# A change to a kernel

A Trainium2 kernel in raw Bass. Each change is traced through the code before it is run; then its result is given, and at the end why.

## The inputs

From the reference program:

~~~python
kernel_name = 'mk_adaln_d1_jaxref_r4_48d38d'
~~~

The reference program's inputs, by name, type and shape:

~~~text
L0_attn_x: float32 [4, 1024, 256]
L0_attn_w_qkv: float32 [768, 256]
L0_attn_b_qkv: float32 [768]
L0_attn_w_o: float32 [256, 256]
L0_attn_b_o: float32 [256]
L0_ffn_gate_weight: float32 [32, 256]
L0_ffn_e_score_correction_bias: float32 [32]
L0_ffn_experts_gate_up: float32 [32, 256, 256]
L0_ffn_experts_down: float32 [32, 256, 128]
L0_ffn_shared_gate_w: float32 [256, 256]
L0_ffn_shared_up_w: float32 [256, 256]
L0_ffn_shared_down_w: float32 [256, 256]
L0_c: float32 [4, 256]
L0_wmod: float32 [256, 1536]
~~~

## The kernel

This version passes the check below. Parts that the changes do not touch are left out, as marked.

~~~python
import itertools
from contextlib import ExitStack
import concourse.bass as bass
from concourse import mybir
from concourse.alu_op_type import AluOpType as ALU
ACT = mybir.ActivationFunctionType
F32 = mybir.dt.float32
BF16 = mybir.dt.bfloat16
I32 = mybir.dt.int32
AX = mybir.AxisListType
P = 128
B, S, D = 4, 1024, 256
H, HD = 16, 16
# ... lines 14 to 17 left out
CPB = S // CH
LN_EPS = 1e-5
HG = 4
NG = H // HG
KT = S // P
HALF = P // 2
TERMS = 3
QROWS = TERMS * HD
# ... lines 26 to 28 left out
E, TOPK = 32, 6
# ... lines 30 to 34 left out
WORD = 4
EBITS = 5
TILES = -(-((T * TOPK + E * (HALF - 1)) // HALF) // 2)
MIXED = E // 2
WHOLE = TILES - MIXED
CAP = T + P
LIST_ROWS = E * CAP + E * P
# ... lines 42 to 69 left out
SURE = 104
class Env:
    pass
def wait(eng, sem, value):
    if not isinstance(value, int) or value > 0:
        eng.wait_ge(sem, value)
class Chain:
    def __init__(self, eng, sem, base=0):
        self.eng, self.sem, self.count, self.links = eng, sem, base, 0
    def link(self, instruction):
# ... lines 80 to 82 left out
        self.eng.wait_ge(self.sem, self.count)
# ... lines 84 to 86 left out
    def ready(self):
        self.eng.wait_ge(self.sem, self.count)
# ... lines 89 to 105 left out
def load_group(sp, env, b, g, first=0, end=LOADS):
    n = 0
    for r in range(TERMS):
        for q_or_k, (rows, parts) in enumerate((((env.qa, env.qb), Q_PART), ((env.ka, env.kb), K_PART))):
            for x in range(2):
                for to, part in zip(rows, parts):
                    at = HALF * x + HD * r
                    of = ((g % 2) * HG + x * (HG // 2)) * HD
                    if first <= n < end:
                        sp.dma_start(
                            to[g][at:at + HD],
                            env.qk_parts[q_or_k, part[r], b, g // 2, of:of + HG // 2 * HD, :]
                            .rearrange("(h d) t -> d h t", d=HD)).then_inc(env.loaded[g], 16)
                    n += 1
    if first <= n < end:
# ... lines 121 to 123 left out
def projection_phase(nc, env):
# ... lines 125 to 130 left out
    with ExitStack() as ctx:
# ... lines 132 to 151 left out
        psT = ctx.enter_context(nc.psum_tensor("psT", [P, KC, CH], F32))
        psQK = ctx.enter_context(nc.psum_tensor("psQK", [P, QKT, CH], F32))
# ... lines 154 to 169 left out
        def _(sp):
# ... lines 171 to 173 left out
            def store(c):
                b, u = divmod(c, CPB)
# ... lines 176 to 199 left out
            at = QROWS
            sp.wait_ge(env.key_ones, 1)
            sp.dma_start(env.ka[0][HALF + at:HALF + at + 1], env.ka[0][at + 8:at + 9]).then_inc(ones_in, 16)
            for h in range(1, NG):
                sp.dma_start(env.ka[h][at:at + HALF + 1:HALF], env.ka[0][at + 8:at + 10]).then_inc(ones_in, 16)
# ... lines 205 to 344 left out
        def _(act):
# ... lines 346 to 357 left out
            def first(c, j):
# ... lines 359 to 364 left out
            def second(c, j):
# ... lines 366 to 371 left out
            def chunk(c):
                first(c, 0)
                second(c, 0)
                first(c, 1)
# ... lines 376 to 380 left out
                second(c, 1)
                if c + 2 < NCH:
                    deviation(c + 2)
                first(c, 2)
                first(c, 3)
                second(c, 2)
                second(c, 3)
# ... lines 388 to 397 left out
        def _(pe):
# ... lines 399 to 419 left out
            def modulation():
                pe.wait_ge(scalar_ok, 1)
                pe.wait_ge(wmod_c_in, 16)
                for n in range(2):
                    for m in range(KC):
                        for k in range(KC):
                            at = (n * KC + m) * B
                            last = nc.tensor.matmul(psQK[:, 0, at:at + B],
                                                    wmod_c[:, k, n * D + m * P:n * D + m * P + P], scT[:, k],
                                                    start=(k == 0), stop=(k == KC - 1))
                last.then_inc(product_ok, 1)
            def rows_modulation():
                pe.wait_ge(wmod_r_in, 16)
                pe.wait_ge(modulated, KC * NCH)
                for k in range(KC):
                    for n in range(4):
                        last = nc.tensor.matmul(psT[row_of[n], 0, 0:D], scT[:, k], wmod_r[:, k, n * D:(n + 1) * D],
                                                start=(k == 0), stop=(k == KC - 1))
                last.then_inc(product_ok, 1)
# ... lines 439 to 464 left out
class Ring:
    def __init__(self, pieces, total):
# ... lines 467 to 476 left out
        for step in range(STEPS * B * NG):
            c, w = divmod(step, WINDOW)
# ... lines 479 to 486 left out
def project_half(pe, env, c, half, to):
    if half == 0:
# ... lines 489 to 491 left out
    for i in range(TPC // 2):
        at = (half * TPC // 2 + i) * P
        for m in range(KC):
            mm = env.nc.tensor.matmul(out[:, i], env.vals[:, m, at:at + P], env.wo_g[:, m], start=(m == 0),
# ... lines 496 to 511 left out
def place(pe, env, c, to):
# ... lines 513 to 522 left out
def turned_out(act, env, c, k, of):
# ... lines 524 to 526 left out
    env.nc.scalar.activation(env.h2T_of(c)[:, k], of, ACT.Copy).then_inc(env.h2T_ok, 1)
def half_scores(act, env, c, of):
    act.wait_ge(env.gated, c + 1)
    wait(act, env.bent_turned, c)
    env.nc.scalar.activation(env.bent[:], of[:, 0:TPC * E], ACT.Tanh, scale=0.5).then_inc(env.bent_ok, 1)
def route_part(dve, env, chain, c, d, of):
# ... lines 533 to 541 left out
    def largest(of, width, top=env.top):
        for i in range(TPC):
            ins = v.max(top[:, i], of[:, i, 0:width])
        return ins
    def strike(of, keys, left):
        for i in range(TPC):
            ins = v.match_replace(left[:, i], keys[:, i], of[:, i], STRUCK)
        return ins
    if c < LAST and (d == VALUES or 56 <= d < 70 or d in (100, 104, 107, 109, 117, 118)):
        pass
# ... lines 552 to 558 left out
    elif d in (48, 52):
        half = (d - 48) // 4
        dve.wait_ge(env.projected, 2 * c + half + 1)
        dve.wait_ge(env.biased, c + 1)
        pair = slice(half * TPC // 2, (half + 1) * TPC // 2)
        v.tensor_tensor(env.x2[:, TPC * c + 2 * half:TPC * c + 2 * half + 2], of.rearrange("p (i d) -> p i d", i=2),
# ... lines 565 to 597 left out
    elif 61 <= d < 61 + 3 * ROUNDS:
        n, part = divmod(d - 61, 3)
# ... lines 600 to 647 left out
    elif c < LAST and d == 116:
        dve.wait_ge(env.placed, c + 1)
        wait(dve, env.placed_read, c)
        v.tensor_tensor(env.slot[:], of[:, 0:TPC * E].rearrange("p (i e) -> p i e", i=TPC),
                        bc(env.following[:, c % 2].unsqueeze(1), TPC, E), ALU.add).then_inc(env.picked, 1)
        v.tensor_tensor(env.following[:, (c + 1) % 2], of[:, TPC * E:(TPC + 1) * E], env.following[:, c % 2], ALU.add
# ... lines 654 to 710 left out
    elif d == 116:
        dve.wait_ge(env.placed, c + 1)
        wait(dve, env.placed_read, c)
        then(v.tensor_tensor(env.slot[:], of[:, 0:TPC * E].rearrange("p (i e) -> p i e", i=TPC),
                             bc(env.following[:, c % 2].unsqueeze(1), TPC, E), ALU.add))
        v.tensor_tensor(env.following[:, (c + 1) % 2], of[:, TPC * E:(TPC + 1) * E], env.following[:, c % 2], ALU.add
# ... lines 717 to 727 left out
def attention_phase(nc, env, block):
# ... lines 729 to 735 left out
    with ExitStack() as ctx:
# ... lines 737 to 766 left out
        def piece_at(n):
            n, x = divmod(n, 2)
            n, kh = divmod(n, 2)
            n, qt = divmod(n, KT // QH)
            qh, h = divmod(n, PAIRS)
            return x, h, qh, qt, kh
        def chunk_at(step):
            c, w = divmod(step, WINDOW)
# ... lines 775 to 784 left out
        def pieces_for(step):
            return divmod(4 * (step + AHEAD + KT), PIECES)
        @block.sync
        def _(sp):
# ... lines 789 to 791 left out
            def load_max(k):
                group, qh = divmod(k, QH)
# ... lines 794 to 801 left out
            def store(group):
                b, g = divmod(group, NG)
                sp.wait_ge(o_read, QH * (group + 1))
                for j in range(HG):
                    at = 2 * HD * j
                    sp.dma_start(env.den_d[b, g, j], o_sb[at + HD:at + HD + 1]).then_inc(den_stored, 16)
                for j in range(HG):
                    at = 2 * HD * j
                    sp.dma_start(env.o_d[b, g * HG + j].rearrange("m d r a -> d m (r a)"),
                                 o_sb[at:at + HD].rearrange("d (m r) a -> d m (r a)", m=KC)).then_inc(o_stored, 16)
# ... lines 812 to 814 left out
            def store_inverse(group):
                b, g = divmod(group, NG)
                sp.wait_ge(divided, group + 1)
                u, half = divmod(g, NG // CPB)
                sp.dma_start(env.inv_d[b, u, :, half * HG:(half + 1) * HG].rearrange("r j a -> j r a"), inverse[:]
# ... lines 820 to 823 left out
            def load_values(c, to, of):
                b, u = divmod(c, CPB)
                for m in range(KC):
                    sp.dma_start(
                        to[:, m].rearrange("p (h a) -> p h a", h=H // CPB),
                        of[b, u * H // CPB:(u + 1) * H // CPB].rearrange("h m d r a -> m (d r) h a")[m]
                        ).then_inc(env.vals_in, 16)
            def load_inverse(c):
                b, u = divmod(c, CPB)
# ... lines 833 to 848 left out
            def load_constants():
                for to, of in ((env.wo, env.woT), (env.gate_w, env.gateT), (env.wsg, env.wsgT), (env.wsd, env.wsdT)):
                    sp.dma_start(to[:], of.rearrange("(k p) n -> p k n", p=P)).then_inc(const_in, 16)
# ... lines 852 to 868 left out
            for group in range(NGR):
                c = group // 2 - 1
                if group:
                    finish_values(group - 1)
                    b, g = divmod(group - 1, NG)
# ... lines 874 to 893 left out
        def _(pool):
# ... lines 895 to 925 left out
            for k in range(WORD):
                g.memset(env.shift_w[:, k:k + 1], float(1 << (EBITS * k))).then_inc(env.consts, 1)
            g.memset(env.second[:], float(MIXED)).then_inc(env.consts, 1)
# ... lines 929 to 931 left out
            g.affine_select(out=env.second[:], in_=env.second[:], compare_op=ALU.is_gt, fill=0.0,
                            base=P + 2 - WORD - TILES, pattern=[[1, WORD]], channel_multiplier=1).then_inc(env.consts, 1)
            pool.wait_ge(env.consts, CONSTS - 1)
            g.tensor_tensor(env.tile_no[:, 1], env.tile_no[:, 1], env.second[:], ALU.subtract).then_inc(env.consts, 1)
# ... lines 936 to 1070 left out
        def _(dve):
# ... lines 1072 to 1119 left out
            for step in range(-AHEAD, ALL):
                group, first = pieces_for(step)
                for n in range(4):
                    beside(step, n)
                    if group < NGR:
                        piece_maximum(group, first + n)
                if group < NGR and (first + 4) % HALF_PIECES == 0:
                    finish(QH * group + first // HALF_PIECES)
            env.divide_last = lambda: divide(NGR - 1)
        @block.scalar
        def _(act):
# ... lines 1131 to 1147 left out
            for step in range(ALL):
# ... lines 1149 to 1155 left out
                group, s = divmod(step, STEPS)
# ... lines 1157 to 1162 left out
        def _(pe):
            def bank_free(user):
# ... lines 1165 to 1168 left out
                if before is None:
# ... lines 1170 to 1191 left out
            def scores(step, g, s, pair):
                wait(pe, exp_ok, 2 * (step - 1) + pair + 1)
                qh, kt = s // KT, s % KT
                for q, k, rows in ((qa, ka, QROWS + 1), (qb, kb, QROWS)):
                    for x in (0, 1) if pair == 0 else (1, 0):
                        part = slice(HALF * x, HALF * x + rows)
                        mm = nc.tensor.matmul(psE[:, pair, x], k[g][part, pair, kt * P:(kt + 1) * P],
                                              q[g][part, pair, qh * 512:(qh + 1) * 512], start=(q is qa),
                                              stop=(q is qb))
                mm.then_inc(scored, 1)
            def weighted_values(step):
                group, s = divmod(step, STEPS)
# ... lines 1204 to 1207 left out
                for h in range(HG):
                    x, pair = divmod(h, PAIRS)
# ... lines 1210 to 1212 left out
            def route_products(step):
# ... lines 1214 to 1224 left out
                elif w == PLACE:
                    place(pe, env, c, to)
# ... lines 1227 to 1230 left out
            for step in range(ALL):
                group, s = divmod(step, STEPS)
# ... lines 1233 to 1235 left out
                to, first = pieces_for(step)
                if to < NGR and first == 0:
                    pe.wait_ge(loaded[to % NG], 16 * LOADS * (to // NG + 1))
                scores(step, g, s, 0)
                if to < NGR:
                    piece(to, first)
                scores(step, g, s, 1)
                if to < NGR:
                    piece(to, first + 1)
                at_once = step >= WINDOW and step % WINDOW == GATE
                if at_once and to < NGR:
                    piece(to, first + 2)
# ... lines 1248 to 1251 left out
                elif to < NGR:
                    piece(to, first + 2)
                if to < NGR:
                    piece(to, first + 3)
# ... lines 1256 to 1258 left out
def load_gate_up(sp, env, first, end):
    sp.dma_start(env.gu_w[:, first:end], env.guT[first:end].rearrange("e (k p) n -> p e k n", p=P)).then_inc(env.gu_in, 16)
def numbers_in(eng, regs, of, top):
    eng.reg_load(regs, of)
    return [eng.snap(reg, min_val=0, max_val=top) for reg in regs]
def pad(eng, env, end):
    eng.dma_start(env.lists[bass.ds(end, HALF)], env.pad_row[0:HALF]).then_inc(env.pads_out, 16)
def scatter_chunk(nc, env, c, first=0, end=TPC * TOPK):
    for n in range(first, end):
        i, j = divmod(n, TOPK)
        nc.gpsimd.indirect_dma_start(
            env.lists[:, :], bass.IndirectOffsetOnAxis(ap=env.slot6_of(c)[:, i, j:j + 1], axis=0),
            env.rows_of(c)[:, i, :], None).then_inc(env.scattered[c % CPB], 16)
def closing_phase(nc, env, block):
# ... lines 1273 to 1278 left out
    with ExitStack() as ctx:
# ... lines 1280 to 1288 left out
        begun = env.chosen[:, 0:2]
# ... lines 1290 to 1304 left out
        env.kept = env.bent[:, 0:WORD + 1]
# ... lines 1306 to 1321 left out
        def _(sp):
# ... lines 1323 to 1325 left out
            for e in range(0, E, DOWN_PART):
                sp.dma_start(env.down_w[:, e:e + DOWN_PART], env.downT[e:e + DOWN_PART].rearrange("e p n -> p e n")
# ... lines 1328 to 1333 left out
        def _(act):
# ... lines 1335 to 1358 left out
            for half in range(2):
                act.dma_start(tiles[0:1, half * P:min((half + 1) * P, WHOLE)], table[0:min(P, WHOLE - half * P), half]
# ... lines 1361 to 1365 left out
        def _(dve):
# ... lines 1367 to 1388 left out
            def part(d, of=None):
                route_part(dve, env, steps, LAST, d, of)
# ... lines 1391 to 1403 left out
            def sure_tiles():
# ... lines 1405 to 1410 left out
                link(v.tensor_scalar(sure_cum[:], sure_cum[:], float(SURE), None, ALU.min))
# ... lines 1412 to 1415 left out
                v.tensor_scalar(tile_w[:], env.tile_no[:], float(SURE), -float(E), ALU.is_ge, ALU.mult)
# ... lines 1417 to 1458 left out
            link(v.tensor_tensor_scan(need_cum[:], env.ones_e[:], need_f[:], float(SURE), ALU.mult, ALU.add))
            v.tensor_tensor(total[:], need_cum[:], need_f[:], ALU.subtract)
            link(passed(past_rest, need_cum))
            link(v.tensor_tensor(begun, bc(total[:].unsqueeze(1), 2, E), bc(env.tile_no[:, :, WORD - 1:WORD], 2, E),
# ... lines 1463 to 1465 left out
            link(v.tensor_tensor(begun, past_rest[:, :, WORD - 1], begun, ALU.subtract))
            v.tensor_tensor(tile_e[:], tile_e[:], tile_w[:], ALU.add)
            link(v.tensor_tensor(rest_n[:, :, 1], begun, bc(sure[:].unsqueeze(1), 2, E), ALU.mult))
# ... lines 1469 to 1477 left out
            v.tensor_copy(env.kept[:, 0:WORD], tile_e[:, 1])
            link(v.tensor_copy(env.kept[:, WORD:WORD + 1], tile_r[:, 1:2]))
# ... lines 1480 to 1486 left out
        def _(pe):
            t_ = nc.tensor
            def shared_in(n, m, side):
# ... lines 1490 to 1494 left out
                done, kind = divmod(2 * (SC * n + m) + side - BANKS, 2)
# ... lines 1496 to 1525 left out
            for half in range(2):
                project_half(pe, env, LAST, half, psT[:, half])
# ... lines 1528 to 1541 left out
            place(pe, env, LAST, psGP[:])
# ... lines 1543 to 1548 left out
def expert_phase(nc, env, block):
    DEEP = 8
    HALVES = DEEP // 2
# ... lines 1552 to 1556 left out
    SPAIRS = SURE // 2
    ROUND = SURE // DEEP
    STEPS = TILES + 3
    UPPER = slice(WHOLE - P, P)
    ROWS = P - UPPER.start
    with ExitStack() as ctx:
        def sb(name, shape, dt=F32):
            return ctx.enter_context(nc.sbuf_tensor(name, shape, dt))
        gu_w = env.gu_w
        down_w = env.down_w
        place = env.wo_g[0:1].rearrange("o k d -> o (k d)").bitcast(I32).rearrange("o (t n) -> o t n", n=2)
        even = place.rearrange("o (p j) n -> o p (j n)", j=2)
# ... lines 1569 to 1574 left out
        weights = env.h2T[:]
# ... lines 1576 to 1581 left out
        (weights_ok, x_done, x_ok, dest_ok, gu_done, silu_ok, act_ok, a_done, a_ok, y_done, y_ok,
         marked) = (env.sem("ex_" + n) for n in (
            "weights_ok", "x_done", "x_ok", "dest_ok", "gu_done", "silu_ok", "act_ok", "a_done", "a_ok",
            "y_done", "y_ok", "marked"))
        rows_in, scattered = ([env.sem(f"ex_{n}{u}") for u in range(DEEP)] for n in ("rows_in", "scattered"))
        down_ok, mixed_ok = env.sem("ex_down_ok"), env.sem("ex_mixed_ok")
        downs = xT[:, :, D:2 * D]
        small = env.bent[UPPER]
        kept_e, kept_r = small[:, 0:WORD], small[:, WORD:WORD + 1]
        slot_no, half_e, half_w = (small[:, WORD * n:WORD * (n + 1)] for n in range(2, 5))
        half_r, whole_c, whole_r = (small[:, WORD * 5 + n:WORD * 5 + n + 1] for n in range(3))
        mixed_table = small[:, WORD * 6:WORD * 6 + 2].bitcast(I32)
        half_at, half_f, half_cum, half_now = (env.sfc[UPPER, n] for n in range(4))
        half_past = env.rank[UPPER]
        need_i, half_i = (env.unmasked[UPPER, n, 0:E].bitcast(I32) for n in range(2))
        env.landed = scattered
        env.x_ok, env.act_ok, env.a_ok, env.y_ok = x_ok, act_ok, a_ok, y_ok
        env.x_done, env.dest_ok = x_done, dest_ok
        def over_pairs(eng, pairs):
            for p in range(HALVES):
                pairs(p, p)
            with eng.Fori(1, ROUND) as i:
                for v in range(HALVES):
                    pairs(HALVES * i + v, v)
        def over_tiles(eng, body, passing):
            for u in range(DEEP):
                body(SURE + u, u)
                if u < 2:
                    passing(u)
            eng.wait_ge(env.table_out, 16 * 3)
            with eng.Fori(ROUND + 1, WHOLE // DEEP) as i:
                for u in range(DEEP):
                    body(DEEP * i + u, u)
            for s in range(WHOLE, STEPS):
                body(s, s % DEEP)
        def mixed(t):
            return isinstance(t, int) and t >= WHOLE
        def parts(t):
            return [slice(0, HALF), slice(HALF, P)] if mixed(t) else [slice(0, P)]
        def exists(t):
# ... lines 1622 to 1629 stand in the diff
            singly = 16 * ROUND * (u % 2)
            if mixed(t):
                eng.wait_ge(rows_in[u], 16 * (WHOLE // DEEP + 2 * ((t - WHOLE) // DEEP + 1)) - singly)
            elif isinstance(t, int):
                eng.wait_ge(rows_in[u], 16 * (t // DEEP + 1) - singly)
            else:
                eng.wait_ge(rows_in[u], (t - u) * (16 // DEEP) + 16 - singly)
        def wait_pair_rows(eng, p, v):
# ... lines 1638 to 1670 stand in the diff
            half_at = [sp.alloc_register(f"half_at{n}") for n in range(DEEP)]
            pad_at = [sp.alloc_register(f"pad_at{n}") for n in range(FIRST_PADS)]
            def pad_ends(first, n):
                return numbers_in(sp, pad_at[:n], env.pad_slot[0:1, bass.ds(first, n)], LIST_ROWS - HALF)
            def pair_of_tiles(t, u, row):
                wait(sp, x_done, t - DEEP + 2)
                wait(sp, dest_ok, t - DEEP + 2)
                sp.dma_start(pair_rows[u // 2], env.lists[bass.ds(row, 2 * P)].rearrange("(j p) n -> p j n", p=P)
                             ).then_inc(rows_in[u], 16)
            def pairs_of_round(i, pads=()):
                first = numbers_in(sp, at[:HALVES], even[0:1, bass.ds(HALVES * i, HALVES), 0], LIST_ROWS - 2 * P)
                for v in range(HALVES):
                    if isinstance(i, int) and i == 0 and 2 * v == TPC:
                        sp.wait_ge(env.closing_gu_done, 2 * 2 * (env.closing_chunks - 1))
                    pair_of_tiles(DEEP * i + 2 * v, 2 * v, first[v])
                    if v < len(pads):
                        pad(sp, env, pads[v])
            def tile(t, u, row):
                sp.wait_ge(x_done, t - DEEP + 1)
                sp.wait_ge(dest_ok, t - DEEP + 1)
                sp.dma_start(rows[u], env.lists[bass.ds(row, P)]).then_inc(rows_in[u], 16)
            def half_tiles(t, u, *both):
                sp.wait_ge(x_done, t - DEEP + 1)
                sp.wait_ge(dest_ok, t - DEEP + 1)
                for half, row in enumerate(both):
                    sp.dma_start(rows[u][half * HALF:(half + 1) * HALF], env.lists[bass.ds(row, HALF)]
                                 ).then_inc(rows_in[u], 16)
            sp.wait_ge(env.pads_known, 1)
            for end in pad_ends(0, FIRST_PADS):
                pad(sp, env, end)
            sp.wait_ge(env.table_out, 16 * 2)
            for u in range(CPB):
                sp.wait_ge(env.scattered[u], 16 * TPC * TOPK * ((LAST - u + CPB - 1) // CPB))
            pairs_of_round(0)
            for end in pad_ends(FIRST_PADS, ODD_PADS):
                pad(sp, env, end)
            with sp.Fori(1, 1 + PAD_ROUNDS) as i:
                pairs_of_round(i, pad_ends(PADS * i + (FIRST_PADS + ODD_PADS - PADS), PADS))
            with sp.Fori(1 + PAD_ROUNDS, ROUND) as i:
                pairs_of_round(i)
            sp.wait_ge(mixed_ok, 1)
            sp.dma_start(place[0:1, WHOLE:2 * P], mixed_table).then_inc(env.table_out, 16)
            sp.wait_ge(marked, 1)
            with sp.Fori(ROUND, WHOLE // DEEP) as i:
                first = numbers_in(sp, at, place[0:1, bass.ds(DEEP * i, DEEP), 0], LIST_ROWS - P)
                for u in range(DEEP):
                    tile(DEEP * i + u, u, first[u])
            sp.wait_ge(env.table_out, 16 * 3)
            for t in range(WHOLE, TILES, DEEP):
                first = numbers_in(sp, at, place[0:1, t:t + DEEP, 0], LIST_ROWS - HALF)
                second = numbers_in(sp, half_at, place[0:1, t + MIXED:t + MIXED + DEEP, 0], LIST_ROWS - HALF)
                for u in range(DEEP):
# ... lines 1723 to 1729 stand in the diff
                for j in range(2):
                    for k in range(KC):
                        mm = nc.tensor.transpose(psX[:, v % 2, (2 * k + j) * P:(2 * k + j + 1) * P],
                                                 rows[2 * v + j][:, k * P:(k + 1) * P], env.ident[:])
                mm.then_inc(x_done, 2)
            def gate_up_pair(p, n):
                if isinstance(p, int) and p == 1:
                    pe.wait_ge(env.y_read, env.closing_chunks)
                pe.wait_ge(x_ok, 2 * p + 2)
                pe.wait_ge(weights_ok, p + 1)
                wait(pe, act_ok, 2 * p - 2)
                for side in range(2):
                    for k in range(KC):
                        mm = nc.tensor.matmul(
                            psGU[:, n, side * 2 * P:(side + 1) * 2 * P],
                            weights[:, n, (2 * k + side) * INTER:(2 * k + side + 1) * INTER],
                            xT[:, n, k * 2 * P:(k + 1) * 2 * P], start=(k == 0), stop=(k == KC - 1))
                mm.then_inc(gu_done, 2)
            def down_pair(p, n, e):
                pe.wait_ge(act_ok, 2 * p + 2)
                for j in range(2):
                    wait(pe, y_ok, 2 * p + j - 1)
                    nc.tensor.matmul(psY[:, j, 0:D], act_e[:, n, j * P:(j + 1) * P],
                                     down_w[:, bass.ds(e, 1)].rearrange("p o n -> p (o n)"),
# ... lines 1754 to 1785 stand in the diff
                    for k in range(KC):
                        mm = nc.tensor.transpose(psX[:, u % 2, k * P:(k + 1) * P], rows[u][:, k * P:(k + 1) * P],
                                                 env.ident[:])
# ... lines 1789 to 1795 stand in the diff
                        pe.wait_ge(weights_ok, SPAIRS + t - WHOLE)
                    for k in range(KC):
                        for part in parts(t - 1):
                            w = (weights[:, n, k * 2 * INTER:(k + 1) * 2 * INTER] if part.start else
                                 gu_w[:, bass.ds(e, 1), k].rearrange("p o n -> p (o n)"))
                            mm = nc.tensor.matmul(psGU[part, n, 0:2 * INTER],
# ... lines 1802 to 1816 stand in the diff
                        pe.wait_ge(down_ok, t - 2 - WHOLE)
                    for part in parts(t - 3):
                        w = downs[:, n] if part.start else down_w[:, bass.ds(e, 1)].rearrange("p o n -> p (o n)")
                        mm = nc.tensor.matmul(psY[part, n, 0:D], actT[:, n, part], w, start=True, stop=True)
                    mm.then_inc(y_done, 1)
            pe.wait_ge(env.table_out, 16 * 2)
            pe.wait_ge(env.gu_in, 16 * NG)
            pe.wait_ge(env.down_in, 16 * (E // DOWN_PART))
            over_pairs(pe, pairs)
            over_tiles(pe, body, passing)
        @block.scalar
        def _(act):
            def copy_pair(p, v):
                act.wait_ge(x_done, 2 * p + 2)
                wait(act, gu_done, 2 * p - 2)
                nc.scalar.activation(xT[:, v % 2], psX[:, v % 2], ACT.Copy).then_inc(x_ok, 2)
            def fetch_weights(p, n, e):
                wait(act, gu_done, 2 * p - 2)
                nc.scalar.activation(weights[:, n], gu_w[:, bass.ds(e, 1)].rearrange("p o k n -> p (o k n)"), ACT.Copy
                                     ).then_inc(weights_ok, 1)
            def silu_pair(p, n):
# ... lines 1838 to 1853 stand in the diff
                if exists(t):
                    act.wait_ge(x_done, t + 1)
# ... lines 1856 to 1863 stand in the diff
                    act.wait_ge(gu_done, t)
                    wait(act, act_ok, t - 2)
                    nc.scalar.activation(silu[:, n, 0:INTER], psGU[:, n, 0:INTER], ACT.Silu).then_inc(silu_ok, 1)
# ... lines 1867 to 1875 stand in the diff
            act.wait_ge(env.table_out, 16 * 2)
            act.wait_ge(env.gu_in, 16 * NG)
            over_pairs(act, pairs)
            over_tiles(act, body, passing)
        @block.vector
        def _(dve):
            def dest(t, u, *which):
                wait_round(dve, scattered[u], t, u)
                both = rows[u][:, D:ROW].rearrange("p (k e) -> p k e", k=2)
                for part, e in zip(parts(t), which):
                    copy = nc.vector.tensor_copy(pair[part, u].unsqueeze(2), both[part, :, bass.ds(e, 1)].bitcast(I32))
                copy.then_inc(dest_ok, 1)
            def weigh(t, side, n):
                dve.wait_ge(y_done, t + 1)
                dve.wait_ge(dest_ok, t + 1)
                nc.vector.tensor_scalar(y[:, n], psY[:, side, 0:D], pair[:, n, 0:1].bitcast(F32), None,
                                        ALU.mult).then_inc(y_ok, 1)
            def multiply_pair(p, n):
                dve.wait_ge(silu_ok, 2 * p + 2)
                wait(dve, y_done, 2 * p - 2)
                nc.vector.tensor_tensor(act_e[:, n], psGU[:, n, 2 * P:4 * P], silu[:, n], ALU.mult).then_inc(act_ok, 2)
            def weigh_pair(p, v):
                for j in range(2):
                    weigh(2 * p + j, j, 2 * v + j)
            link = env.closing_chain.link
            v_ = nc.vector
            def odd_halves():
                link(v_.tensor_tensor(half_now, env.following[UPPER, 0], env.list_at[UPPER], ALU.subtract))
                link(v_.tensor_scalar(need_i, half_now, float(HALF - 1), None, ALU.add))
                link(v_.tensor_scalar(half_i, need_i, HALF.bit_length() - 1, 1, ALU.arith_shift_right, ALU.bitwise_and))
                link(v_.tensor_scalar(need_i, need_i, P.bit_length() - 1, None, ALU.arith_shift_right))
                v_.tensor_copy(half_f, half_i)
                link(v_.tensor_scalar(half_at, need_i, float(P), -1.0, ALU.mult, ALU.add))
                link(v_.tensor_tensor_scan(half_cum, env.ones_e[UPPER], half_f, 0.0, ALU.mult, ALU.add))
            def half_of_slot():
                link(v_.tensor_scalar(slot_no, env.tile_no[UPPER, 1], 2.0, -2.0 * WHOLE - E, ALU.mult, ALU.add))
                v_.tensor_tensor(half_now, half_cum, half_f, ALU.subtract)
                v_.tensor_tensor(half_at, half_at, env.list_at[UPPER], ALU.add)
                link(v_.scalar_tensor_tensor(out=slot_no, in0=env.second[UPPER], scalar=1.0 / MIXED, in1=slot_no,
                                             op0=ALU.mult, op1=ALU.add))
                link(v_.tensor_tensor(slot_no, slot_no, half_cum[:, E - 1:E].to_broadcast([ROWS, WORD]), ALU.add))
                v_.tensor_tensor(half_past, half_cum.unsqueeze(1).to_broadcast([ROWS, WORD, E]),
                                 slot_no.unsqueeze(2).to_broadcast([ROWS, WORD, E]), ALU.is_le)
            def row_of_half():
                link(v_.tensor_tensor(half_now, half_now, slot_no[:, WORD - 1:WORD].to_broadcast([ROWS, E]), ALU.is_le))
                link(v_.tensor_tensor(half_now, half_now, half_past[:, WORD - 1], ALU.subtract))
                link(v_.tensor_tensor(half_now, half_now, half_at, ALU.mult))
                v_.tensor_reduce(half_e, half_past, AX.X, ALU.add)
                v_.tensor_reduce(half_r, half_now, AX.X, ALU.add)
                v_.tensor_scalar(half_w, kept_e, float(E - 1), None, ALU.min)
                link(v_.tensor_scalar(whole_c, kept_e[:, WORD - 1:WORD], float(CAP), None, ALU.mult))
                link(v_.scalar_tensor_tensor(out=whole_r, in0=kept_r, scalar=float(P), in1=whole_c, op0=ALU.mult,
                                             op1=ALU.add))
            def mixed_tiles():
                v_.scalar_tensor_tensor(out=half_w, in0=slot_no, scalar=0.0, in1=half_w, op0=ALU.is_lt, op1=ALU.mult)
                link(v_.scalar_tensor_tensor(out=whole_r, in0=env.second[UPPER, WORD - 1:WORD], scalar=float(HALF // MIXED),
                                             in1=whole_r, op0=ALU.mult, op1=ALU.add))
                link(v_.scalar_tensor_tensor(out=whole_r, in0=slot_no[:, WORD - 1:WORD], scalar=0.0, in1=whole_r,
                                             op0=ALU.is_lt, op1=ALU.mult))
                v_.tensor_tensor(mixed_table[:, 0:1], whole_r, half_r, ALU.add)
                link(v_.tensor_tensor(half_w, half_w, half_e, ALU.add))
                link(v_.tensor_tensor(half_w, half_w, env.shift_w[UPPER], ALU.mult))
# ... lines 1938 to 1957 stand in the diff
                weigh_pair(SPAIRS - 2 + u, HALVES - 2 + u)
            def body(t, u):
                if exists(t - 2):
                    dve.wait_ge(a_done, t - 1 - SURE)
                    wait(dve, y_done, t - 4)
                    nc.vector.tensor_copy(actT[:, u % 2], psA[:, u % 2, 0:P]).then_inc(a_ok, 1)
                if exists(t - 1):
                    n = (u + 1) % 2
                    dve.wait_ge(silu_ok, t)
                    if isinstance(t, int) and t <= SURE + 2:
                        dve.wait_ge(y_done, 2 * (t - SURE + SPAIRS - 2))
                    wait(dve, a_done, t - 2 - SURE)
# ... lines 1970 to 1976 stand in the diff
                    weigh(t - 3, (u + 1) % 2, (u - 3) % DEEP)
            dve.wait_ge(env.table_out, 16 * 2)
            over_pairs(dve, pairs)
            over_tiles(dve, body, passing)
        @block.gpsimd
        def _(pool):
            def send(done, n):
                pool.wait_ge(y_ok, done)
                pool.sem_inc(env.consts, 1)
                nc.gpsimd.indirect_dma_start(
                    env.results[:, :], bass.IndirectOffsetOnAxis(ap=pair[:, n, 1:2], axis=0), y[:, n], None
                    ).then_inc(scattered[n], 16)
            def send_round(i, first):
                for k in range(DEEP):
                    send(DEEP * i + (k + first + 1 - DEEP), (first + k) % DEEP)
            lists = TPC * TOPK - env.early_lists
            first = TILES % DEEP
            unrolled = first + -(-(BETWEEN * lists - first) // DEEP) * DEEP
            for t in range(unrolled):
                send(t + 1, t % DEEP)
                if t % BETWEEN == 0 and t < BETWEEN * lists:
                    scatter_chunk(nc, env, LAST, env.early_lists + t // BETWEEN, env.early_lists + t // BETWEEN + 1)
            rounds = unrolled // DEEP
            mark_at = SURE // DEEP - 2
            with pool.Fori(1 + rounds, 1 + mark_at) as i:
                send_round(i, first)
            for u in range(CPB):
                pool.wait_ge(env.scattered[u], 16 * B * TPC * TOPK)
            pool.wait_ge(env.pads_out, 16 * E)
            nc.gpsimd.memset(mark[:], 0.0).then_inc(marked, 1)
            with pool.Fori(1 + mark_at, TILES // DEEP + 1) as i:
                send_round(i, first)
def combine_phase(nc, env, block):
    WIDE = 2
    NCH = T // P // WIDE
    BUFS = 4
    SUMS = 2
    SC = SHARED // P
    BANKS = 3
    late = [c * CH // P // WIDE + i for c in LATE for i in range(TPC // WIDE)]
    order = [*(c for c in range(NCH) if c not in late), *late]
    with ExitStack() as ctx:
# ... lines 2019 to 2023 left out
        half = TOPK // 2
        def rows_of_pe(n):
            return half - 1 if n < 6 or n >= NCH - 2 else half
# ... lines 2027 to 2074 left out
        def _(dve):
# ... lines 2076 to 2106 left out
            for n, c in enumerate(order):
# ... lines 2108 to 2112 left out
                for j in (*range(rows_of_pe(n), half), *range(half + 1, TOPK)):
                    chain.link(v.tensor_tensor(six[:, u, :, half], six[:, u, :, half], six[:, u, :, j], ALU.add))
                dve.wait_ge(halves_done, n + 1)
                v.tensor_tensor(six[:, u, :, half], six[:, u, :, half], psS[:, n % SUMS], ALU.add).then_inc(halves_read, 1)
                dve.wait_ge(halves_read, n + 1)
                chain.link(v.tensor_tensor(six[:, u, :, half], six[:, u, :, half],
                                           env.modb[:, b, 3].unsqueeze(1).to_broadcast([P, WIDE, D]), ALU.mult))
                wait(dve, stored[u], 16 * (n // BUFS))
                v.tensor_tensor(result[:, u], six[:, u, :, half], env.x2[:, WIDE * c:WIDE * (c + 1)], ALU.add
                                ).then_inc(added, 1)
        @block.tensor
        def _(pe):
            def late_in(k, m, side):
                if m == 0 and side == 0:
                    pe.wait_ge(*turned_in(k))
                done, kind = divmod(2 * (SC * k + m) + side - BANKS, 2)
# ... lines 2129 to 2157 left out
            pe.wait_ge(env.a_ok, TILES - SURE)
# ... lines 2159 to 2211 left out
def declare_routing(nc, env, ctx):
# ... lines 2213 to 2220 left out
    env.gu_w = env.wide[:, 0:E * KC * 2 * INTER].rearrange("p (e k n) -> p e k n", e=E, k=KC)
    env.down_w = env.wide[:, E * KC * 2 * INTER:].rearrange("p (e n) -> p e n", e=E)
# ... lines 2223 to 2252 left out
    env.before, env.ones = (sb(n, [P, P], BF16) for n in ("before", "ones"))
    numbers = sb("numbers", [P, 4, WORD])
    env.tile_no, env.second, env.shift_w = numbers[:, 0:2], numbers[:, 2], numbers[:, 3]
# ... lines 2256 to 2324 left out
~~~

## The check

Each version is built for the chip and then run in the instruction-level simulator with its race detector on. The run must end, and the outputs must be finite and agree with the reference within bounds. A version can fail by a data race, a semaphore race, a deadlock, NaN or inf, wrong values, a read of memory that it has not written, or a refusal by the build. The simulator fills memory that was never written with NaN and refuses most reads of bytes that still belong to an earlier tile.

## Change 1, to the kernel above

~~~diff
--- before.py
+++ after.py
@@ -1622,8 +1622,13 @@
             return not isinstance(t, int) or SURE <= t < TILES
         def known(p):
             return not isinstance(p, int) or p >= 0
-        def word_at(eng, at):
-            return eng.value_load(place[0:1, bass.ds(at, 1), 1], min_val=0, max_val=(1 << EBITS * WORD) - 1)
+        def load_words(eng, regs, first):
+            eng.reg_load(regs, place[0:1, bass.ds(first + (WORD - 1), len(regs), WORD), 1])
+        def words_in(eng, regs):
+            return [eng.snap(reg, min_val=0, max_val=(1 << EBITS * WORD) - 1) for reg in regs]
+        def words_at(eng, regs, first):
+            load_words(eng, regs, first)
+            return words_in(eng, regs)
         def in_word(word, n):
             return (word >> (EBITS * n)) & (E - 1)
         def wait_rows(eng, t, u):
@@ -1638,33 +1643,6 @@
             eng.wait_ge(rows_in[2 * v], 16 * (p // HALVES + 1) if isinstance(p, int) else (p - v) * (16 // HALVES) + 16)
         def wait_round(eng, sem, t, u):
             wait(eng, sem, 16 * (t // DEEP) if isinstance(t, int) else (t - u) * (16 // DEEP))
-        def halves(eng):
-            words = {}
-            def expert_of_half(t, half):
-                k, n = divmod(t - WHOLE, WORD)
-                if (half, k) not in words:
-                    words[half, k] = word_at(eng, WHOLE + half * MIXED + WORD * k + WORD - 1)
-                return in_word(words[half, k], n)
-            return expert_of_half
-        def experts(eng, over=None):
-            words = {}
-            def expert(t, u, back):
-                k, n = divmod(u - back + WORD - 1, WORD)
-                if isinstance(t, int):
-                    key = (t - u) // DEEP, k
-                else:
-                    key = "round", k
-                if key in words:
-                    pass
-                elif over is not None and k == DEEP // WORD and key[0] in ("round", ROUND):
-                    eng.reg_load(over, place[0:1, bass.ds(t - u + WORD * k, 1), 1])
-                    words[key] = eng.snap(over, min_val=0, max_val=(1 << EBITS * WORD) - 1)
-                elif over is not None and k == 0 and key[0] in ("round", ROUND):
-                    words[key] = eng.snap(over, min_val=0, max_val=(1 << EBITS * WORD) - 1)
-                else:
-                    words[key] = word_at(eng, t - u + WORD * k)
-                return in_word(words[key], n)
-            return expert
         @block.sync
         def _(sp):
             at = [sp.alloc_register(f"row_at{n}") for n in range(DEEP)]
@@ -1723,7 +1701,8 @@
                     half_tiles(t + u, u, first[u], second[u])
         @block.tensor
         def _(pe):
-            over = pe.alloc_register("word_over")
+            down_words = [pe.alloc_register(f"down_words{n}") for n in range(DEEP // WORD)]
+            tile_words = [pe.alloc_register(f"tile_words{n}") for n in range(DEEP // WORD + 1)]
             def turn_pair(p, v):
                 wait_pair_rows(pe, p, v)
                 wait(pe, x_ok, 2 * p - 2)
@@ -1754,32 +1733,28 @@
                                      start=True, stop=True).then_inc(y_done, 1)
             begun = [None, None]
             def pairs(p, v):
-                first = 2 * (p - v)
-                if v == 0:
-                    if isinstance(p, int):
-                        begun[0] = word_at(pe, 0)
-                    else:
-                        begun[0] = pe.snap(over, min_val=0, max_val=(1 << EBITS * WORD) - 1)
                 turn_pair(p, v)
                 if known(p - 1):
                     gate_up_pair(p - 1, (v + 1) % 2)
-                if v == 1:
-                    begun[1] = word_at(pe, first + WORD)
-                if v == 3:
-                    pe.reg_load(over, place[0:1, bass.ds(first + DEEP, 1), 1])
+                if v == 0:
+                    if isinstance(p, int):
+                        begun[1:] = words_at(pe, down_words[1:], 0)
+                    else:
+                        begun[:] = words_at(pe, down_words, 2 * p - WORD)
                 if known(p - 2):
-                    down_pair(p - 2, v % 2, in_word(*((begun[0], 0), (begun[0], 1), (begun[0], 3), (begun[1], 1))[v]))
-            expert, expert_of_half = experts(pe, over), halves(pe)
+                    down_pair(p - 2, v % 2, in_word(begun[v // 2], 2 * (v % 2)))
+            window = [None] * len(tile_words)
+            def expert_back(u, back):
+                return in_word(window[(u - back) // WORD + 1], (u - back) % WORD)
             def passing(u):
-                last = expert(SURE, 0, 2)
                 if u == 0:
                     gate_up_pair(SPAIRS - 1, 1)
-                    down_pair(SPAIRS - 2, 0, expert(SURE, 0, 3))
-                else:
-                    down_pair(SPAIRS - 1, 1, last)
+                    load_words(pe, tile_words, SURE - WORD)
+                    window[:] = words_in(pe, tile_words)
+                down_pair(SPAIRS - 2 + u, u, expert_back(2 * u, WORD))
             def body(t, u):
-                if u == 0 and exists(t - 1) and not mixed(t - 1):
-                    expert(t, u, 1)
+                if u == 0 and exists(t - 1):
+                    window[:] = words_in(pe, tile_words)
                 if exists(t):
                     wait_rows(pe, t, u)
                     wait(pe, x_ok, t - 1)
@@ -1789,7 +1764,7 @@
                     mm.then_inc(x_done, 1)
                 if exists(t - 1):
                     n = (u + 1) % 2
-                    e = expert_of_half(t - 1, 0) if mixed(t - 1) else expert(t, u, 1)
+                    e = expert_back(u, 1)
                     pe.wait_ge(x_ok, t)
                     wait(pe, act_ok, SURE - 2 if isinstance(t, int) and t == SURE + 1 else t - 2)
                     if mixed(t - 1):
@@ -1802,15 +1777,16 @@
                                                   xT[:, n, k * P + part.start:k * P + part.stop], w,
                                                   start=(k == 0), stop=(k == KC - 1))
                     mm.then_inc(gu_done, 1)
-                    if u + 1 < DEEP and exists(t) and not mixed(t):
-                        expert(t + 1, u + 1, 1)
+                if u == DEEP - 1:
+                    kept = expert_back(u, 3) if exists(t - 3) else None
+                    load_words(pe, tile_words, t + 1 - WORD)
                 if exists(t - 2):
                     pe.wait_ge(act_ok, t - 1)
                     wait(pe, a_ok, t - 3 - SURE)
                     nc.tensor.transpose(psA[:, u % 2, 0:P], act_e[:, u % 2, 0:P], env.ident[:]).then_inc(a_done, 1)
                 if exists(t - 3):
                     n = (u + 1) % 2
-                    e = expert_of_half(t - 3, 0) if mixed(t - 3) else expert(t, u, 3)
+                    e = kept if u == DEEP - 1 else expert_back(u, 3)
                     pe.wait_ge(a_ok, t - 2 - SURE)
                     wait(pe, y_ok, t - 4)
                     if mixed(t - 3):
@@ -1838,16 +1814,20 @@
                 act.wait_ge(gu_done, 2 * p + 2)
                 wait(act, act_ok, 2 * p - 2)
                 nc.scalar.activation(silu[:, n], psGU[:, n, 0:2 * P], ACT.Silu).then_inc(silu_ok, 2)
-            begun = [None]
+            pair_words = [act.alloc_register(f"pair_words{n}") for n in range(DEEP // WORD)]
+            half_words = [act.alloc_register(f"half_words{n}") for n in range(MIXED // WORD)]
+            begun, seconds = [None, None], []
             def pairs(p, v):
-                if v % 2 == 0:
-                    begun[0] = word_at(act, 2 * p + WORD - 1)
+                if v == 0:
+                    begun[:] = words_at(act, pair_words, 2 * p)
                 if isinstance(p, int) and p == 0:
                     act.wait_ge(env.closing_y_done, env.closing_chunks - 1)
                     fetch_weights(p, v, in_word(begun[0], 0))
                 copy_pair(p, v)
                 if not isinstance(p, int) or p > 0:
-                    fetch_weights(p, v % 2, in_word(begun[0], 2 * (v % 2)))
+                    fetch_weights(p, v % 2, in_word(begun[v // 2], 2 * (v % 2)))
+            def expert_of_second_half(t):
+                return in_word(seconds[(t - WHOLE) // WORD], (t - WHOLE) % WORD)
                 if known(p - 1):
                     silu_pair(p - 1, (v + 1) % 2)
             def body(t, u):
@@ -1856,8 +1836,10 @@
                     wait(act, gu_done, t - 1)
                     nc.scalar.activation(xT[:, u % 2, 0:D], psX[:, u % 2, 0:D], ACT.Copy).then_inc(x_ok, 1)
                 if exists(t) and mixed(t):
+                    if t == WHOLE:
+                        seconds.extend(words_at(act, half_words, WHOLE + MIXED))
                     nc.scalar.activation(
-                        weights[:, u % 2], gu_w[:, bass.ds(expert_of_half(t, 1), 1)].rearrange("p o k n -> p (o k n)"),
+                        weights[:, u % 2], gu_w[:, bass.ds(expert_of_second_half(t), 1)].rearrange("p o k n -> p (o k n)"),
                         ACT.Copy).then_inc(weights_ok, 1)
                 if exists(t - 1):
                     n = (u + 1) % 2
@@ -1867,9 +1849,8 @@
                 if exists(t - 2) and mixed(t - 2):
                     act.wait_ge(y_done, t - 3)
                     nc.scalar.activation(
-                        downs[:, u % 2], down_w[:, bass.ds(expert_of_half(t - 2, 1), 1)].rearrange("p o n -> p (o n)"),
+                        downs[:, u % 2], down_w[:, bass.ds(expert_of_second_half(t - 2), 1)].rearrange("p o n -> p (o n)"),
                         ACT.Copy).then_inc(down_ok, 1)
-            expert_of_half = halves(act)
             def passing(u):
                 if u == 0:
                     silu_pair(SPAIRS - 1, 1)
@@ -1938,20 +1919,21 @@
                 with nc.allow_low_precision(reason="whole numbers below 2 ** 20"):
                     v_.tensor_reduce(mixed_table[:, 1:2], half_w, AX.X, ALU.add).then_inc(mixed_ok, 1)
             table_parts = (odd_halves, half_of_slot, row_of_half, mixed_tiles)
-            begun = [None]
+            first_words, second_words = ([dve.alloc_register(f"{k}_words{n}") for n in range(DEEP // WORD)]
+                                         for k in ("first", "second"))
+            begun, seconds = [None, None], [None, None]
             def pairs(p, v):
-                if v % 2 == 0:
-                    begun[0] = word_at(dve, 2 * p + WORD - 1)
+                if v == 0:
+                    begun[:] = words_at(dve, first_words, 2 * p)
                 dve.wait_ge(x_done, 2 * p + 2)
                 for j in range(2):
-                    dest(2 * p + j, 2 * v + j, in_word(begun[0], 2 * (v % 2)))
+                    dest(2 * p + j, 2 * v + j, in_word(begun[v // 2], 2 * (v % 2)))
                 if known(p - 1):
                     multiply_pair(p - 1, (v + 1) % 2)
                 if known(p - 2):
                     weigh_pair(p - 2, (v - 2) % HALVES)
                 if isinstance(p, int):
                     table_parts[p]()
-            expert, expert_of_half = experts(dve), halves(dve)
             def passing(u):
                 if u == 0:
                     multiply_pair(SPAIRS - 1, 1)
@@ -1970,7 +1952,11 @@
                     nc.vector.tensor_tensor(act_e[:, n, 0:P], psGU[:, n, INTER:2 * INTER], silu[:, n, 0:INTER],
                                             ALU.mult).then_inc(act_ok, 1)
                 if exists(t):
-                    which = [expert_of_half(t, half) for half in range(2)] if mixed(t) else [expert(t, u, 0)]
+                    if u == 0:
+                        begun[:] = words_at(dve, first_words, t)
+                        if mixed(t):
+                            seconds[:] = words_at(dve, second_words, t + MIXED)
+                    which = [in_word(of[u // WORD], u % WORD) for of in ((begun, seconds) if mixed(t) else (begun,))]
                     dve.wait_ge(x_done, t + 1)
                     dest(t, u, *which)
                 if exists(t - 3):
~~~

### Trace

1. The diff, hunk by hunk.
 - Helpers: `word_at` becomes `load_words`, `words_in` and `words_at`, one `reg_load` of several words from `place` with a stride of WORD.
 - `halves` and `experts` are removed; they held register reads, no semaphore waits.
 - PE: register `over` becomes `down_words` (2) and `tile_words` (3).
 - PE `pairs`, `passing`, `body`: experts now come from `begun` and `window`; a reload stands at u = 7.
 - ACT: `pair_words`, `half_words`, `seconds`; `pairs` loads at v = 0; a new `expert_of_second_half` is put in beside `pairs`; `body` uses it.
 - DVE: `first_words`, `second_words`; `pairs` and `body` load at the start of a round.

2. Constants. T = 4096, so T·TOPK + E·63 = 24576 + 2016 = 26592. Divided by 64 and rounded up this is 416, so TILES = 208, MIXED = 16, WHOLE = 192. SURE = 104, SPAIRS = 52, ROUND = 13. `place` has 512 words of one partition viewed as 256 entries of 2.

3. Does the strided load name the right entries? The old `expert` read entry t-u+4k with `k, n = divmod(u - back + WORD - 1, WORD)`. For u-back = 0 that is entry t-u, n = 3, so entry i carries tiles i-3 to i. The new `bass.ds(first + (WORD - 1), len(regs), WORD)` reads first+3, first+7, ..., which carry tiles first to first+3, and so on. The two agree. A list of registers in `reg_load` is already used in `numbers_in`.

4. PE `pairs` words. At p = 0, v = 0, `begun[1:]` gets entry 3. At p = 2, v = 2, `down_pair(0, ...)` takes `begun[1]`, n = 0: tile 0, right. In a loop trip with p = 4 at v = 0, the load starts at 4 and reads entries 7 and 11. `down_pair(2)` takes tile 4 and v = 1 takes n = 2, tile 6. Both are right.

5. PE `window`. In `passing(0)` the load starts at 100: entries 103, 107, 111. `expert_back(0, 4)` is index 0, n = 0, tile 100, for pair 50; `expert_back(2, 4)` is n = 2, tile 102, for pair 51. In `body`, u = 0 and back 1 gives index 0, n = 3, tile t - 1. At u = 7, t = 111, the load starts at 108 for the next round. At t = 191 it reads 191, 195, 199; entries from 192 arrive by the third `table_out` increment, and `eng.wait_ge(env.table_out, 16 * 3)` precedes that loop. At t = 207 the entries are 207, 211, 215, within 256.

6. At u = 7, does the reload disturb the expert of t-3? `kept = expert_back(u, 3)` is taken before `load_words`, from values that were snapped. Whether the shift and mask are emitted before the reload is not shown by the printed lines. This remains open, but it concerns only steps after the pairs.

7. ACT `pairs`. `begun[:] = words_at(act, pair_words, 2 * p)` at v = 0 reads entries 2p+3 and 2p+7, and `begun[v // 2]` with n = 2(v % 2) gives tile 2p. Right for p = 0 to 3 and in the loop. The first two `table_out` increments, which fill entries 0 to 191, are awaited before `over_pairs`.

8. Where do the last two lines of ACT `pairs` now belong? After the change the text reads:
 `fetch_weights(p, v % 2, in_word(begun[v // 2], 2 * (v % 2)))`
 `def expert_of_second_half(t):`
 `return in_word(seconds[(t - WHOLE) // WORD], (t - WHOLE) % WORD)`
 `if known(p - 1):`
 `silu_pair(p - 1, (v + 1) % 2)`
 The `def` stands at the indent of `def pairs`, so it ends `pairs`. The `if known(p - 1)` has the indent of the `return`, so it belongs to `expert_of_second_half`, after its return, and never runs. Python accepts this: `p` and `v` are names in unreachable code. `pairs` on ACT therefore issues only the weight fetch and the copy.

9. Does another caller issue those instructions? `silu_pair` is otherwise called only in ACT `passing(0)`, as `silu_pair(SPAIRS - 1, 1)`, after all the pairs. The increment is `nc.scalar.activation(silu[:, n], ...).then_inc(silu_ok, 2)`. The other increment of `silu_ok` is in `body`, by 1, after the pairs too. So `silu_ok` stays 0 throughout `over_pairs`.

10. The waits, by hand, on each engine.
 - DVE: pairs(0) does its `dest` copies. pairs(1) reaches `multiply_pair(0, 0)`, whose first line is `dve.wait_ge(silu_ok, 2 * p + 2)`, that is 2. It holds at 0. The `.then_inc(act_ok, 2)` behind it never fires, so `act_ok` stays 0.
 - PE: pairs(0) and pairs(1) run, with `gate_up_pair(0)` needing x_ok 2 and weights_ok 1, which ACT supplies. pairs(2) turns pair 2 and runs `gate_up_pair(1)`, whose `act_ok` wait is for 0. Then `down_pair(0)` has `pe.wait_ge(act_ok, 2 * p + 2)`, that is 2, and holds.
 - ACT: it copies pair 2 once x_done is 6 and gu_done is 2. At p = 3 `act.wait_ge(x_done, 2 * p + 2)` asks for 8. PE gives x_done 6 and stands before `turn_pair(3)`. ACT holds.
 - ACT could reach `passing(0)` only after p = 51, which needs PE. PE needs DVE, and DVE needs ACT. The ring is closed.
 - `dest` on DVE and the sends on Pool cannot help: none of them increments `silu_ok`, `act_ok` or x_done.

11. Could something fail before? Up to p = 2 the accesses of ACT are guarded: the copy into `xT[:, 0]` for pair 2 waits gu_done 2, and `fetch_weights(2, 0)` waits the same. The removed silu instruction only takes away a reader of `psGU` and a writer of `silu`, and the DVE reader of `silu` is itself held. The Trainium skill's page on debugging hangs names an unsatisfiable set of semaphore waits as a usual cause at kernel level, which fits this picture.

12. DVE `body`: at u = 0 `words_at(dve, first_words, t)` reads t+3 and t+7, and for t = 192 the second load starts at 208, entries 211 and 215. The indices are right, though the run does not come that far.

13. Weighing. The index arithmetic of the new word loads holds, and step 6 is only a possibility in later code. The lost `silu_pair` of step 8 is met on every schedule in the second pair, and leaves DVE, PE and ACT waiting on each other. The forecast is that the run never ends.

Verdict before the run: it deadlocks (chance of passing: 2 in 100).

### Result

The version deadlocked.

~~~text
DeadlockException: Deadlock detected!
simulate(): machine quiescent with 5 timeline(s) still parked — deadlock:
  Core 0: DVE waits for ACT, ACT waits for PE, PE waits for DVE.
  The program has branches, so an instruction said to be still to come may never run.
  Core 0: DVE is stuck at I-17559 (EventSemaphore, just before kernel.py:1877): ex_silu_ok (Sem213) is 0 and must be >= 2. ACT I-16945 (Activation, kernel.py:1816) would add 2, but comes 46 instructions after I-16816, where ACT is stuck; 32 more instructions would add to it.
  Core 0: ACT is stuck at I-16816 (EventSemaphore, just before kernel.py:1808): ex_x_done (Sem209) is 6 and must be >= 8. PE I-15103 (Matmult, kernel.py:1711) would add 2, but comes 8 instructions after I-15087, where PE is stuck; 36 more instructions would add to it.
  Core 0: PE is stuck at I-15087 (RegisterAlu, just before kernel.py:1731): ex_act_ok (Sem214) is 0 and must be >= 2. DVE I-17560 (TensorTensor, kernel.py:1877) would add 2, but comes 1 instruction after I-17559, where DVE is stuck; 39 more instructions would add to it.
  Core 0: PL is stuck at I-18815 (EventSemaphore, just before kernel.py:1972): ex_y_ok (Sem218) is 0 and must be >= 1. DVE I-17591 (TensorScalarPtr, kernel.py:1872) would add 1, but comes 16 instructions after I-17559, where DVE is stuck; 47 more instructions would add to it.
  ... the rest is left out
~~~

## Trying a fix

Step 8 found it: `silu_pair(p - 1, (v + 1) % 2)` is unreachable inside `expert_of_second_half`. Hence DVE's `ex_silu_ok` 0 against 2, PE's `ex_act_ok` 0 against 2, and ACT's `ex_x_done` 6 against 8. The repair returns the call to ACT `pairs`, with the helper after it.

~~~diff
--- before.py
+++ after.py
@@ -1827,8 +1827,8 @@
                 if not isinstance(p, int) or p > 0:
                     fetch_weights(p, v % 2, in_word(begun[v // 2], 2 * (v % 2)))
+                if known(p - 1):
+                    silu_pair(p - 1, (v + 1) % 2)
             def expert_of_second_half(t):
                 return in_word(seconds[(t - WHOLE) // WORD], (t - WHOLE) % WORD)
-                if known(p - 1):
-                    silu_pair(p - 1, (v + 1) % 2)
             def body(t, u):
                 if exists(t):
~~~

ACT again issues one silu per pair from pair 0 to 50, and `passing(0)` supplies pair 51, so `silu_ok` reaches each count DVE awaits. The word indices agree with the old ones. The deadlock hid the later tiles: the remaining risk is `kept` at u = 7, should its expression be evaluated only after the reload of `tile_words`. Snapped values make that unlikely, so a pass is expected. Chance of passing: 88 in 100.

The patched version passed the check.

The run confirms the cause and the restored order on ACT; it was made in the simulator, and the patched version was not run on a chip. The patch cures the fault: the silu of each pair is issued again, with only the waits that `silu_pair` itself holds, which the kernel had before the change. It gives up no part of the change. The doubt about `kept` at u = 7 met no fault there, though no run tested that line alone.

## Why change 1 failed

The deciding rule is Python's, applied to the printed code: a `def` at a function's own indent ends that function, and lines behind a `return` at the indent of that `return`, in the same block, never run. A wait can then be met only by an increment that its own waiter does not block. Before the change the call of `silu_pair` stood inside the loop over pairs and met these same waits. A chip would hang as well; the Trainium skill's page on debugging hangs names unsatisfiable semaphore waits as a cause.

The trace in hindsight. Step 8 decided it, by reading the indent of the two lines after `return`; steps 9 and 10 made it a ring, and both hold.

One reason is false, without consequence: step 2 says the quotient by 64 is rounded up to 416. The printed `// HALF` rounds 415.5 down to 415, and only the halving rounds up, so TILES is 208 all the same.

The doubt of step 6, whether `kept` survives the reload of `tile_words`, is not reached by the failing run. The patched version keeps those lines unchanged and passed, so the simulator meets no fault there; that run does not speak for a chip. Step 7's filling of entries 0 to 191 rests partly on closing-phase lines that are left out.

To carry over. When a change inserts a nested `def` into a function body, check by indent which function now owns the lines below it and whether a `return` precedes them; if they held a semaphore increment, follow each wait on it.
